# A change to a kernel

A Trainium2 kernel in raw Bass. Each change is traced through the code before it is run; then its result is given, and at the end why.

## The inputs

From the reference program:

~~~python
kernel_name = 'mk_gps_d2_gnn_r16_e1eab3'
~~~

The reference program's inputs, by name, type and shape:

~~~text
x: float32 [3125, 256]
src: int32 [50000]
dst: int32 [50000]
edge_weight: float32 [50000]
L0_gnn_W1: float32 [256, 256]
L0_gnn_b1: float32 [256]
L0_gnn_W2: float32 [256, 256]
L0_gnn_b2: float32 [256]
L0_mix_w_qkv: float32 [768, 256, 5]
L0_mix_bn_gamma: float32 [768]
L0_mix_bn_beta: float32 [768]
L0_mix_w_dw: float32 [768, 1, 5]
L0_mix_w_pw: float32 [768, 32, 1]
L0_mix_w_res: float32 [256, 512, 1]
L0_mix_b_res: float32 [256]
L0_ffn_Wr: float32 [256, 8]
L0_ffn_br: float32 [8]
L0_ffn_W1: float32 [8, 256, 512]
L0_ffn_b1: float32 [8, 512]
L0_ffn_W2: float32 [8, 512, 256]
L0_ffn_b2: float32 [8, 256]
L0_ffn_gamma: float32 [256]
L0_ffn_beta: float32 [256]
L1_gnn_W1: float32 [256, 1024]
L1_gnn_b1: float32 [1024]
L1_gnn_W2: float32 [1024, 256]
L1_gnn_b2: float32 [256]
L1_mix_kln_weight: float32 [8, 1, 32]
L1_mix_kln_bias: float32 [8, 1, 32]
L1_mix_vln_weight: float32 [8, 1, 32]
L1_mix_vln_bias: float32 [8, 1, 32]
L1_ffn_gate_w: float32 [256, 16]
L1_ffn_gate_b: float32 [16]
L1_ffn_w1: float32 [16, 256, 512]
L1_ffn_b1: float32 [16, 512]
L1_ffn_w2: float32 [16, 512, 256]
L1_ffn_b2: float32 [16, 256]
L1_ffn_gamma: float32 [256]
L1_ffn_beta: float32 [256]
~~~

## The kernel

This version passes the check below. Parts that the changes do not touch are left out, as marked.

~~~python
import math
from contextlib import ExitStack
import numpy as np
import concourse.bass as bass
from concourse import mybir
F32 = mybir.dt.float32
I32 = mybir.dt.int32
U32 = mybir.dt.uint32
BF16 = mybir.dt.bfloat16
ALU = mybir.AluOpType
ACT = mybir.ActivationFunctionType
AX = mybir.AxisListType
ds = bass.ds
P = 128
N = 3125
D = 256
KD = D // P
E = 50000
U = 5
T = -(-N // P)
NP = T * P
NI = T // U
TAIL = N - (T - 1) * P
assert T % U == 0
C = 4
GE = C * P
B = 4
G = -(-E // (GE * B)) * B
GB = G // B
W = 96
MAXR = -(-N // W)
NA = NP + P
BIG = 16384.0
CH = U * P
HALF = CH // 2
NCH = NP // CH
TD = 3 * D
KQ = TD // P
HID1 = 1024
F0, E0 = 512, 8
F1, E1 = 512, 16
TOPK = 2
TILES1 = (TOPK * N + E1 * (P - 1)) // P
PAIRS = -(-TILES1 // 2)
SLOTS = 2 * PAIRS * P
HC = 32
HEADS = D // HC
CAPACITY = float(math.ceil(N * 1.25 / E0))
NORMS = ("l0", "f0", "f0z", "l1", "f1", "f1z")
MAXNORM = float(np.float32(1.0 - 1e-5))
ATANH_MAX = math.atanh(MAXNORM)
TINY = 1e-30
class Asked:
    def __init__(self, engine, asked, answered):
        self.engine, self.asked, self.answered, self.n = engine, asked, answered, 0
    def ask(self, instruction):
        self.n += 1
        instruction.then_inc(self.asked, 1)
        self.engine.wait_ge(self.answered, self.n)
    def take(self):
        self.n += 1
        self.engine.wait_ge(self.asked, self.n)
    def give(self, instruction):
        instruction.then_inc(self.answered, 1)
class Chain:
    def __init__(self, engine, semaphore):
        self.engine, self.semaphore = engine, semaphore
        self.before, self.n, self.base = 0, 0, None
    def __call__(self, instruction):
        instruction.then_inc(self.semaphore, 1)
        self.n += 1
        at = self.before + self.n
        self.engine.wait_ge(self.semaphore, at if self.base is None else self.base + at)
    def enter(self, i, per):
        self.before, self.n, self.per, self.base = self.before + self.n, 0, per, i * per
    def leave(self, times):
        assert self.n == self.per, (self.n, self.per)
        self.before, self.n, self.base = self.before + self.per * times, 0, None
def kernel_body(nc, A, out):
    with ExitStack() as ctx:
        def sb(name, shape, dt=F32):
            return ctx.enter_context(nc.sbuf_tensor(name, shape, dt))
        semaphores = {}
        def S(name):
            if name not in semaphores:
                semaphores[name] = ctx.enter_context(nc.semaphore(name))
            return semaphores[name]
        X = sb("X", [P, T, D])
        big = sb("big", [P, KD * NP + (KD + 1) * NA])
        XNT = big[:, 0:KD * NP].rearrange("p (k n) -> p k n", k=KD)
        ACC = big[:, KD * NP:KD * NP + (KD + 1) * NA].rearrange("p (k n) -> p k n", k=KD + 1)
        MB = sb("MB", [P, T, D])
        ident = sb("ident", [P, P])
        iota = sb("iota", [P, W])
# ... lines 95 to 98 left out
        before = sb("before", [P, P])
        pcol = sb("pcol", [P, 2])
        tables = sb("tables", [P, 4, (G + 1) * C])
        def table(k):
            return tables[:, k, :].rearrange("p (g c) -> p g c", c=C)
# ... lines 104 to 111 left out
        idxs = sb("idxs", [P, U, C], I32)
# ... lines 113 to 119 left out
        NWORK = 20640
        work = sb("work", [P, NWORK])
        PS = ctx.enter_context(nc.psum_tensor("PS", [P, 8, 512], F32))
        xn_dram = nc.dram_tensor("xn_table", (NP, D), F32).ap()
        xe_dram = nc.dram_tensor("expert_rows", (SLOTS + TOPK * P, D), F32).ap()
        xs_dram = nc.dram_tensor("xs_table", (NP, D), F32).ap()
        def areas(*sizes, start=0):
            at, found = start, []
            for n in sizes:
                found.append(work[:, at:at + n])
                at += n
            assert at <= NWORK, at
            return found
        def v3(ap, b):
            return ap.rearrange("p (a b) -> p a b", b=b)
# ... lines 135 to 138 left out
        GATHER = B * C * D + 3 * C * W
# ... lines 140 to 183 left out
        e_w1 = big[:, 0:E1 * KD * F1].rearrange("p (e k f) -> p e k f", e=E1, k=KD)
        e_w2_, = areas(E1 * 4 * D)
        e_w2 = e_w2_.rearrange("p (e k f) -> p e k f", e=E1, k=4)
        FREE1 = E1 * 4 * D
        gate_, grow_ = areas(KD * E1, E1, start=GATHER)
        gate = v3(gate_, E1)
        lg_, o1_, o2_, cnt_, rk_, top_, topi_ = areas(*[T * E1] * 5, T * 8, T * 8, start=FREE1)
        lg, o1, o2, cnt, rk = (v3(a, E1) for a in (lg_, o1_, o2_, cnt_, rk_))
        top, topi = v3(top_, 8), v3(topi_, 8).bitcast(U32)
        sct_, = areas(3 * D, start=FREE1 + 5 * T * E1 + 16 * T)
        sct = v3(sct_, D)
        NTILE = 2 * PAIRS
        xs_, xt_, eh_, eht_, ys_, b3_, sel_, eji_, slots_ = areas(
            2 * D, 2 * D, 2 * F1, 2 * F1, 2 * D, (F1 + D) // 2, P, NTILE, 2 * T, start=FREE1)
        xs, xt, ys = v3(xs_, D), xt_.rearrange("p (s k n) -> p s k n", s=2, k=KD), v3(ys_, D)
        eh, eht = v3(eh_, F1), eht_.rearrange("p (s k n) -> p s k n", s=2, k=4)
        b3 = b3_.bitcast(BF16)
        sel = v3(sel_.bitcast(BF16), P)
        eji = eji_.bitcast(I32)
        slots = v3(slots_.bitcast(I32), T)
        wide = v3(eh_, E1)
        nt_, ts_, te_ = (st[:, :, :].rearrange("p a b -> p (a b)")[:, k * E1:(k + 1) * E1] for k in range(3))
        tflat = tables[:, :, :].rearrange("p a b -> p (a b)")
        bf_, bg_ = (tflat[:, k * (F1 + D):(k + 1) * (F1 + D)] for k in range(2))
        ej_ = tflat[:, 2 * (F1 + D):2 * (F1 + D) + NTILE]
        cmb_, gb1_ = areas(U * TOPK * D, 2 * D)
        cmb = cmb_.rearrange("p (u k d) -> p u k d", u=U, k=TOPK)
        gb1 = v3(gb1_, D)
        block = ctx.enter_context(nc.Block())
        def stage_end(eng, k):
            eng.drain().then_inc(S("stages"), 1)
            eng.wait_ge(S("stages"), 5 * k)
        def col(ap, t):
            return ap[:, ds(t, 1)]
        def tile_of(ap, t):
            return ap[:, ds(t, 1), :].rearrange("p a b -> p (a b)")
        def row(ap):
            return ap.rearrange("(a n) -> a n", a=1)
        full_groups, last_group = E // GE, E % GE
# ... lines 223 to 236 left out
        def root_of(fn, ap, scale=1.0):
            fn.take()
            fn.give(nc.scalar.activation(ap, ap, ACT.Sqrt, scale=scale))
# ... lines 240 to 293 left out
        def table_store(sp, s, dram):
            with sp.Fori(0, NI) as i:
                sp.wait_ge(S(s + "_mb"), i * U + U)
                sp.dma_start(dram.rearrange("(t p) d -> p t d", p=P)[:, ds(i * U, U), :],
                             MB[:, ds(i * U, U), :]).then_inc(S(s + "_table"), 16)
            sp.wait_ge(S(s + "_table"), 16 * NI)
        def gather_pool(pool, s, dram, r, b):
            for q in range(B):
                n = r * G + b * B + q
                nxt = (q + 1) % B
                pool.wait_ge(S(f"{s}_rows{nxt}"), (r * GB + b + (q + 1) // B) * (16 * C))
                nc.gpsimd.tensor_copy(idxs[:, nxt, :], tile_of(idx, b * B + q + 1)).then_inc(S(s + "_idxs"), 1)
                pool.wait_ge(S(s + "_sum"), n + 1)
                pool.wait_ge(S(s + "_idxs"), n + r + 1)
                nc.gpsimd.sem_inc(S("idxs_seen"), 1)
                for j in range(C):
                    nc.gpsimd.indirect_dma_start(
                        out=gath[:, q, j, :], out_offset=None, in_=dram,
                        in_offset=bass.IndirectOffsetOnAxis(ap=idxs[:, q, j:j + 1], axis=0),
                    ).then_inc(S(f"{s}_rows{q}"), 16)
        def first_indices(pool, s, r):
            pool.wait_ge(S(s + "_idxs"), r * (G + 1))
            nc.gpsimd.tensor_copy(idxs[:, 0, :], tile_of(idx, 0)).then_inc(S(s + "_idxs"), 1)
        def gather_pe(pe, s, r, b, q, degrees):
            n = r * G + b * B + q
            h = q % 2
            pe.wait_ge(S(s + "_oh"), r * (G + 1) + b * B + q + 1)
            pe.wait_ge(S(f"{s}_rows{q}"), (r * GB + b + 1) * (16 * C))
            pe.wait_ge(S(s + "_added"), n + 1)
            for k in range(KD):
                for j in range(C):
                    ins = nc.tensor.matmul(PS[:, 5 + h, k * W:(k + 1) * W], gath[:, q, j, k * P:(k + 1) * P],
                                           oh[:, h, j, :], start=j == 0, stop=j == C - 1)
            if degrees:
                for j in range(C):
                    ins = nc.tensor.matmul(PS[:, 5 + h, KD * W:(KD + 1) * W], ones16[:, :], oh16[:, h, j, :],
                                           start=j == 0, stop=j == C - 1)
            ins.then_inc(S(s + "_sum"), 1)
        def windows(s, g, h, weighted):
            for j in range(C):
                at = rel[:, ds(g, 1), j:j + 1].rearrange("p a c -> p (a c)")
                wt_j = ewt[:, ds(g, 1), j:j + 1].rearrange("p a c -> p (a c)")
                if weighted:
                    nc.vector.tensor_scalar(oh16[:, h, j, :], iota[:, :], at, None, ALU.is_equal)
                    ins = nc.vector.tensor_scalar(oh[:, h, j, :], iota[:, :], at, wt_j, ALU.is_equal, ALU.mult)
                else:
                    ins = nc.vector.tensor_scalar(oh[:, h, j, :], iota[:, :], at, None, ALU.is_equal)
            ins.then_inc(S(s + "_oh"), 1)
        def gather_dve(v, s, r, b, q, weighted, step=None):
            g = b * B + q
            planes = KD + 1 if weighted else KD
            windows(s, g + 1, (q + 1) % 2, weighted)
            if step:
                step(b, q)
            v.wait_ge(S(s + "_sum"), r * G + g + 1 + B)
            start = v.value_load(base[0:1, ds(g, 1)], min_val=0, max_val=N)
            into = ACC[:, 0:planes, ds(start, W)]
            nc.vector.tensor_tensor(into, into, v3(PS[:, 5 + q % 2, 0:planes * W], W), ALU.add)\
                .then_inc(S(s + "_added"), 1)
            v.wait_ge(S(s + "_added"), r * G + g + 1 + 2)
        def next_round(v, s, r):
            nc.vector.tensor_scalar(rel[:, 0:G, :], rel[:, 0:G, :], -float(W), None, ALU.add)\
                .then_inc(S(s + "_round"), 1)
            nc.vector.tensor_scalar(base[:, :], base[:, :], float(W), float(N), ALU.add, ALU.min)\
                .then_inc(S(s + "_round"), 1)
            v.wait_ge(S(s + "_round"), r * 2 + 2)
        def gather_pool_all(pool, s, dram):
            first_indices(pool, s, 0)
            with pool.Fori(0, GB) as b:
                gather_pool(pool, s, dram, 0, b)
            more = pool.value_load(rounds[0:1, 0:1], min_val=1, max_val=MAXR)
            with pool.If(more > 1):
                with pool.Fori(1, more) as r:
                    first_indices(pool, s, r)
                    with pool.Fori(0, GB) as b:
                        gather_pool(pool, s, dram, r, b)
        def gather_pe_all(pe, s, degrees, step):
            nc.tensor.sem_inc(S(s + "_sum"), B)
            with pe.Fori(0, GB) as b:
                for q in range(B):
                    gather_pe(pe, s, 0, b, q, degrees)
                    step(b, q)
            more = pe.value_load(rounds[0:1, 0:1], min_val=1, max_val=MAXR)
            with pe.If(more > 1):
                with pe.Fori(1, more) as r:
                    with pe.Fori(0, GB) as b:
                        for q in range(B):
                            gather_pe(pe, s, r, b, q, degrees)
# ... lines 382 to 396 left out
        def slot(u):
            return PS[:, u % 4, 0:D]
        def slot_free(t, u):
            return t + 1 + {0: 4, 4: 1}.get(u, 0)
        def bank(u):
            return PS[:, u, 0:D]
        def up_pe(pe, s, c, weights, rhs, at0, units):
            for m, w in enumerate(weights):
                for h in range(2):
                    n = m * 2 + h
                    pe.wait_ge(S(s + "_upfree"), at0 + n + 1)
                    for k in range(KD):
                        ins = nc.tensor.matmul(PS[:, 4 + n % 4, 0:HALF], w[k], rhs(k, c * CH + h * HALF),
                                               start=k == 0, stop=k == KD - 1)
                    ins.then_inc(S(s + "_up"), 1)
        def up_act(act, s, c, units, at0, func, bias, into):
            for m in range(units // 2):
                for h in range(2):
                    n = m * 2 + h
                    act.wait_ge(S(s + "_up"), at0 + n + 1)
                    nc.scalar.activation(into(m)[:, h * HALF:(h + 1) * HALF], PS[:, 4 + n % 4, 0:HALF], func,
                                         bias=bias(m)).then_inc(S(s + "_upfree"), 1)
        def epilogue_act(act, s):
            act.wait_ge(S("norms"), NORMS.index(s) + 1)
            with act.Fori(0, NI) as i:
                for u in range(U):
                    t = i * U + u
                    nc.scalar.activation(tile_of(MB, t), tile_of(MB, t), ACT.Identity, bias=col(nm, t),
                                         scale=col(rs, t)).then_inc(S("mbn"), 1)
        def epilogue_dve(v, ch, s, gb):
            with v.Fori(0, NI) as i:
                ch.enter(i, 3)
                v.wait_ge(S("mbn"), i * U + U + (0 if s == "f0z" else T))
                mb = MB[:, ds(i * U, U), :]
                xx = X[:, ds(i * U, U), :]
                ch(nc.vector.tensor_tensor(mb, mb, gb[:, 0:1, :].to_broadcast((P, U, D)), ALU.mult))
                ch(nc.vector.tensor_tensor(mb, mb, gb[:, 1:2, :].to_broadcast((P, U, D)), ALU.add))
                ch(nc.vector.tensor_tensor(xx, xx, mb, ALU.add))
                if s == "f1z":
                    v.sem_inc(S("x_final"), 1)
            ch.leave(NI)
        @block.sync
        def _(sp):
            def load(dst, src, name):
                sp.dma_start(dst, src).then_inc(S(name), 16)
# ... lines 442 to 496 left out
            stage_end(sp, 8)
            load(gate, A["f1_wg"].rearrange("(k p) e -> p k e", p=P), "w_gate")
            load(grow_[0:1, :], row(A["f1_bg"]), "w_gate")
            load(bf_[0:E1, 0:F1], A["f1_b1"], "w_gate")
            load(bf_[0:E1, F1:F1 + D], A["f1_b2"], "w_gate")
            stage_end(sp, 9)
            load(e_w1, A["f1_w1"].rearrange("e (k p) f -> p e k f", p=P), "w_f1")
            load(e_w2, A["f1_w2"].rearrange("e (k p) f -> p e k f", p=P), "w_f1")
            sp.wait_ge(S("f1_scattered"), 1)
            with sp.Fori(0, PAIRS + 1) as i:
                for k in range(2):
                    sp.wait_ge(S("f1_tx"), i * 2 + k + 1)
                    sp.dma_start(xs[:, k, :], xe_dram[ds((i * 2 + k) * P, P), :]).then_inc(S(f"f1_xs{k}"), 16)
            stage_end(sp, 10)
            load(gb1[:, 0, :], A["f1_gamma"].partition_broadcast(P), "w_f1n")
            load(gb1[:, 1, :], A["f1_beta"].partition_broadcast(P), "w_f1n")
            with sp.Fori(0, NI - 1) as i:
                sp.wait_ge(S("x_final"), i + 1)
                sp.dma_start(out[0:(T - U) * P, :].rearrange("(t p) d -> p t d", p=P)[:, ds(i * U, U), :],
                             X[:, ds(i * U, U), :]).then_inc(S("out"), 16)
            sp.wait_ge(S("x_final"), NI)
            sp.dma_start(out[(T - U) * P:(T - 1) * P, :].rearrange("(t p) d -> p t d", p=P),
                         X[:, T - U:T - 1, :]).then_inc(S("out"), 16)
            sp.dma_start(out[(T - 1) * P:N, :], X[0:TAIL, T - 1, :]).then_inc(S("out"), 16)
            sp.wait_ge(S("out"), 16 * (NI + 1))
        @block.gpsimd
        def _(pool):
# ... lines 524 to 565 left out
            stage_end(pool, 7)
            stage_end(pool, 8)
            stage_end(pool, 9)
            pool.wait_ge(S("slots_zero"), 16 * KD)
            with pool.Fori(0, T) as t:
                for k in range(TOPK):
                    pool.wait_ge(S("f1_sct"), t * TOPK + k + 1)
                    nc.gpsimd.tensor_copy(idxs[:, k, 0:1], slots[:, k, ds(t, 1)]).then_inc(S("f1_idxs"), 1)
                    pool.wait_ge(S("f1_idxs"), t * TOPK + k + 1)
                    pool.sem_inc(S("idxs_seen"), 1)
                    nc.gpsimd.indirect_dma_start(
                        out=xe_dram, out_offset=bass.IndirectOffsetOnAxis(ap=idxs[:, k, 0:1], axis=0),
                        in_=sct[:, k, :], in_offset=None).then_inc(S(f"f1_put{k}"), 16)
                    pool.wait_ge(S(f"f1_put{k}"), t * 16 + 16)
                    pool.sem_inc(S("f1_sct_free"), 1)
            nc.gpsimd.sem_inc(S("f1_scattered"), 1)
            nc.gpsimd.sem_inc(S("f1_ys_free"), 2)
            with pool.Fori(0, PAIRS) as i:
                for k in range(2):
                    pool.wait_ge(S("f1_ys"), i * 2 + k + 1)
                    pool.sem_inc(S("idxs_seen"), 1)
                    nc.gpsimd.dma_start(xe_dram[ds((i * 2 + k) * P, P), :], ys[:, k, :]).then_inc(S(f"f1_out{k}"), 16)
                for k in range(2):
                    pool.wait_ge(S(f"f1_out{k}"), i * 16 + 16)
# ... lines 590 to 593 left out
            with pool.Fori(0, NI) as i:
                for u in range(U):
                    t = i * U + u
                    pool.wait_ge(S("f1_cmb"), t + 1)
                    nc.gpsimd.tensor_copy(idxs[:, u, 0:TOPK], slots[:, :, ds(t, 1)].rearrange("p k a -> p (k a)"))\
                        .then_inc(S("f1_idxs"), 1)
                    pool.wait_ge(S("f1_idxs"), TOPK * T + t + 1)
                    pool.sem_inc(S("idxs_seen"), 1)
                    for k in range(TOPK):
                        nc.gpsimd.indirect_dma_start(
                            out=cmb[:, u, k, :], out_offset=None, in_=xe_dram,
                            in_offset=bass.IndirectOffsetOnAxis(ap=idxs[:, u, k:k + 1], axis=0),
                        ).then_inc(S(f"f1_got{u}"), 16)
        @block.scalar
        def _(act):
            fn = Asked(act, S("asked"), S("answered"))
# ... lines 610 to 616 left out
            act.wait_ge(S("gram"), 1)
            nc.scalar.activation(gram, PS[:, 5:7, 0:D], ACT.Copy).then_inc(S("gram_sb"), 1)
            root_of(fn, bnu)
            stage_end(act, 2)
            def mixer_relu(t):
                act.wait_ge(S("mix_conv"), t + 1)
                act.wait_ge(S("mix_hh"), t + 1)
                for j in range(KQ):
                    nc.scalar.activation(hh[:, 2 + j, :], PS[:, j // 4, (j % 4) * P:(j % 4 + 1) * P], ACT.Relu,
                                         bias=bnt[:, j:j + 1], scale=bns[:, j:j + 1]).then_inc(S("mix_h"), 1)
                act.wait_ge(S("mix_h"), t * KQ + KQ)
                nc.scalar.activation(hsq, hh[:, 2:8, :], ACT.Square)
# ... lines 629 to 710 left out
            fn.take()
            fn.give(nc.scalar.activation(sc[:, 1, :], sc[:, 0, :], ACT.Exp))
            stage_end(act, 9)
            with act.Fori(0, T) as t:
                for k in range(TOPK):
                    act.wait_ge(S("f1_sct_free"), t * TOPK + k + 1)
                    act.sem_inc(S("act_seen"), 1)
                    nc.scalar.activation(sct[:, k, :], tile_of(MB, t), ACT.Copy).then_inc(S("f1_sct"), 1)
            act.wait_ge(S("f1_scattered"), 1)
            def copy_xt(n, k):
                act.wait_ge(S("f1_tx"), n + 1 + 2)
                nc.scalar.activation(xt[:, k, :, :], v3(PS[:, k, 0:D], P), ACT.Copy).then_inc(S("f1_xt"), 1)
            for k in range(2):
                copy_xt(k, k)
            with act.Fori(0, PAIRS) as i:
                for k in range(2):
                    act.wait_ge(S("f1_h"), i * 2 + k + 1)
                    act.wait_ge(S("f1_th"), i * 2 + k + 1)
                    nc.scalar.activation(eh[:, k, :], PS[:, 2 + k, :], ACT.Relu).then_inc(S("f1_eh"), 1)
                for k in range(2):
                    copy_xt(i * 2 + 2 + k, k)
            stage_end(act, 10)
# ... lines 733 to 735 left out
        def _(pe):
# ... lines 737 to 743 left out
            nc.tensor.transpose(PS[0:1, 3, 0:G], gb2[:, 0:1], ident[0:G, 0:G])
            nc.tensor.transpose(PS[0:1, 3, P:P + G], gb2[:, 1:2], ident[0:G, 0:G]).then_inc(S("tab_t"), 1)
            stage_end(pe, 1)
            for m in range(KD):
# ... lines 748 to 775 left out
            def mixer_conv(t):
                for j in range(KQ):
                    for k in range(KD):
                        ins = nc.tensor.matmul(PS[:, j // 4, (j % 4) * P:(j % 4 + 1) * P],
                                               wc[:, k, j * P:(j + 1) * P], H0T[:, k, ds(t * P, P)],
                                               start=k == 0, stop=k == KD - 1)
                ins.then_inc(S("mix_conv"), 1)
# ... lines 783 to 866 left out
            def mixer1_pe(t, q):
                if q == 3:
                    pe.wait_ge(S("m1_z"), t + 1)
                    for m in range(KD):
                        nc.tensor.matmul(PS[:, 0, m * P:(m + 1) * P], zb[:, m * P:(m + 1) * P], zb[:, m * P:(m + 1) * P],
                                         start=False, stop=False, skip_group_check=True)
                        nc.tensor.matmul(PS[:, 2, m:m + 1], zb[:, m * P:(m + 1) * P], ones[:, 0:1],
                                         start=False, stop=False, skip_group_check=True)
                    nc.tensor.matmul(PS[:, 1, 0:D], ones[:, :], zb[:, 0:D],
                                     start=False, stop=False, skip_group_check=True).then_inc(S("m1_mm"), 1)
# ... lines 877 to 897 left out
                    ins.then_inc(S("g1_dn"), 1)
            stage_end(pe, 8)
            nc.tensor.sem_inc(S("f1_gate"), U)
            pe.wait_ge(S("w_gate"), 64)
            def gate_pe(i, u, t):
                pe.wait_ge(S("f1_stg"), t + 1)
                ins = nc.tensor.matmul(PS[:, u, D:D + E1], ones[0:1, :], grow_[0:1, :], start=True, stop=False)
                for k in range(KD):
                    ins = nc.tensor.matmul(PS[:, u, D:D + E1], stg2[:, u, k, :], gate[:, k, :],
                                           start=False, stop=k == KD - 1)
                ins.then_inc(S("f1_gate"), 1)
            ln_tiles_pe(pe, "f1", after=gate_pe)
            pe.wait_ge(S("f1_cnt"), 1)
            nc.tensor.matmul(PS[:, 5, 0:T * E1], before[:, :], cnt_, start=True, stop=True)
            nc.tensor.matmul(PS[:, 6, 0:T * E1], ones[:, :], cnt_, start=True, stop=True).then_inc(S("f1_rank"), 1)
            stage_end(pe, 9)
            pe.wait_ge(S("w_f1"), 32)
            pe.wait_ge(S("f1_b3"), 1)
            def transpose_x(n, k):
                pe.wait_ge(S(f"f1_xs{k}"), 16 + (n - k) * 8)
                for m in range(KD):
                    ins = nc.tensor.transpose(PS[:, k, m * P:(m + 1) * P], xs[:, k, m * P:(m + 1) * P], ident[:, :])
                ins.then_inc(S("f1_tx"), 1)
            nc.tensor.sem_inc(S("f1_tx"), 2)
            nc.tensor.sem_inc(S("f1_th"), 2)
            nc.tensor.sem_inc(S("f1_y"), 2)
            for k in range(2):
                transpose_x(k, k)
            with pe.Fori(0, PAIRS) as i:
                for k in range(2):
                    n = i * 2 + k
                    pe.wait_ge(S("f1_xt"), n + 1)
                    pe.wait_ge(S("f1_sel"), n + 1)
                    e = pe.value_load(eji[0:1, ds(n, 1)], min_val=0, max_val=E1 - 1)
                    nc.tensor.matmul(PS[:, 2 + k, :], sel[0:96, k, :], b3[0:96, 0:F1], start=True, stop=False)
                    for m in range(KD):
                        ins = nc.tensor.matmul(PS[:, 2 + k, :], xt[:, k, m, :],
                                               e_w1[:, ds(e, 1), m, :].rearrange("p a f -> p (a f)"),
                                               start=False, stop=m == KD - 1)
                    ins.then_inc(S("f1_h"), 1)
                for k in range(2):
                    n = i * 2 + k
                    pe.wait_ge(S("f1_eh"), n + 1)
                    for m in range(4):
                        ins = nc.tensor.transpose(PS[:, 4 + k, m * P:(m + 1) * P], eh[:, k, m * P:(m + 1) * P], ident[:, :])
                    ins.then_inc(S("f1_th"), 1)
                    if k == 0:
                        for q in range(2):
                            transpose_x(i * 2 + 2 + q, q)
                for k in range(2):
                    n = i * 2 + k
                    e = pe.value_load(eji[0:1, ds(n, 1)], min_val=0, max_val=E1 - 1)
                    pe.wait_ge(S("f1_ht"), n + 1)
                    nc.tensor.matmul(PS[:, 6 + k, 0:D], sel[0:96, k, :], b3[0:96, F1:F1 + D], start=True, stop=False)
                    for m in range(4):
                        ins = nc.tensor.matmul(PS[:, 6 + k, 0:D], eht[:, k, m, :],
                                               e_w2[:, ds(e, 1), m, :].rearrange("p a f -> p (a f)"),
                                               start=False, stop=m == 3)
                    ins.then_inc(S("f1_y"), 1)
            stage_end(pe, 10)
        @block.vector
        def _(v):
# ... lines 960 to 1112 left out
            R = lambda k, n=E0: r0[0:1, k, 0:n]
# ... lines 1114 to 1234 left out
            def gate_dve(i, u, t):
                v.wait_ge(S("f1_free"), t + 1 + U)
                v.wait_ge(S("f1_gate"), t + 1)
                nc.vector.tensor_copy(stg2[:, u, :, :], XNT[:, :, ds(t * P, P)]).then_inc(S("f1_stg"), 1)
                v.wait_ge(S("f1_gate"), t + 1 + U)
                nc.vector.tensor_copy(tile_of(lg, t), PS[:, u, D:D + E1]).then_inc(S("f1_lg"), 1)
# ... lines 1241 to 1255 left out
            def by_node(ap):
                return ap.rearrange("p (t a) -> p t a", a=1).to_broadcast((P, T, E1))
            def by_expert(ap, n=T):
                return ap.rearrange("p (a e) -> p a e", a=1).to_broadcast((P, n, E1))
# ... lines 1260 to 1284 left out
                ch(nc.vector.tensor_scalar(sc[:, 7, 0:1], pcol[:, 0:1], float(SLOTS + k * P), None, ALU.add))
                ch(nc.vector.scalar_tensor_tensor(out=slot_f, in0=sc[:, 6, :], scalar=sc[:, 7, 0:1], in1=slot_f,
                                                  op0=ALU.mult, op1=ALU.add))
            v.wait_ge(S("w_gate"), 64)
            stage_end(v, 9)
            for k in range(TOPK):
                ch(nc.vector.tensor_copy(slots[:, k, :], sc[:, 4 + k, :]))
            v.sem_inc(S("f1_sct_free"), 2)
            jj = iota[:, 0:NTILE].rearrange("p (j a) -> p j a", a=1).to_broadcast((P, NTILE, E1))
            ch(nc.vector.tensor_tensor(wide, by_expert(te_, NTILE), jj, ALU.is_le))
            ch(nc.vector.tensor_reduce(out=ej_[:, 0:NTILE], in_=wide, axis=AX.X, op=ALU.add))
            ch(nc.vector.tensor_scalar(ej_[:, 0:NTILE], ej_[:, 0:NTILE], float(E1 - 1), None, ALU.min))
            ch(nc.vector.tensor_copy(eji[:, 0:NTILE], ej_[:, 0:NTILE]))
            ch(nc.vector.memset(b3[0:96, :], 0.0))
            for k in range(3):
                ch(nc.vector.tensor_copy(b3[32 * k:32 * k + E1, :], bf_[0:E1, :]))
                if k < 2:
                    ch(nc.vector.tensor_copy(bg_[0:E1, :], b3[32 * k:32 * k + E1, :]))
                    ch(nc.vector.tensor_tensor(bf_[0:E1, :], bf_[0:E1, :], bg_[0:E1, :], ALU.subtract))
            ch(nc.vector.tensor_scalar(pcol[:, 1:2], pcol[:, 0:1], 32.0, -32.0, ALU.is_ge, ALU.mult))
            ch(nc.vector.tensor_tensor(sc[:, 7, 0:1], pcol[:, 0:1], pcol[:, 1:2], ALU.add))
            ch(nc.vector.tensor_scalar(pcol[:, 1:2], pcol[:, 0:1], 64.0, -32.0, ALU.is_ge, ALU.mult))
            ch(nc.vector.tensor_tensor(pcol[:, 1:2], pcol[:, 1:2], sc[:, 7, 0:1], ALU.add))
            v.sem_inc(S("f1_b3"), 1)
            v.wait_ge(S("f1_scattered"), 1)
            with v.Fori(0, PAIRS) as i:
                for k in range(2):
                    n = i * 2 + k
                    v.wait_ge(S("f1_y"), n + 1)
                    nc.vector.tensor_scalar(sel[0:96, k, :], ej_[0:96, ds(n, 1)].to_broadcast((96, P)),
                                            pcol[0:96, 1:2], None, ALU.is_equal).then_inc(S("f1_sel"), 1)
                for k in range(2):
                    n = i * 2 + k
                    v.wait_ge(S("f1_th"), n + 1 + 2)
                    nc.vector.tensor_copy(eht[:, k, :, :], v3(PS[:, 4 + k, :], P)).then_inc(S("f1_ht"), 1)
                for k in range(2):
                    n = i * 2 + k
                    v.wait_ge(S("f1_y"), n + 1 + 2)
                    v.wait_ge(S("f1_ys_free"), n + 1)
                    nc.vector.tensor_copy(ys[:, k, :], PS[:, 6 + k, 0:D]).then_inc(S("f1_ys"), 1)
            stage_end(v, 10)
            nc.vector.sem_inc(S("f1_cmb"), U)
            with v.Fori(0, NI) as i:
                for k in range(TOPK):
                    for u in range(U):
                        t = i * U + u
                        if k == 0:
                            v.wait_ge(S(f"f1_got{u}"), i * 32 + 32)
                        ins = nc.vector.scalar_tensor_tensor(out=tile_of(MB, t), in0=cmb[:, u, k, :],
                                                             scalar=col((p1, p2)[k], t), in1=tile_of(MB, t),
                                                             op0=ALU.mult, op1=ALU.add)
# ... lines 1336 to 1343 left out
def kernel(**inputs):
# ... lines 1345 to 1348 left out
    pointwise = a["L0_mix_w_pw"][channels, :, 0].reshape(TD // HC, HC, HC).transpose(0, 2, 1).reshape(TD, HC)
    def by_partition(v):
        return np.swapaxes(v.reshape(*v.shape[:-1], -1, P), -1, -2)
    laid = {
# ... lines 1353 to 1360 left out
        "g1_w1": a["L1_gnn_W1"], "g1_b1": by_partition(a["L1_gnn_b1"]), "g1_w2": a["L1_gnn_W2"], "g1_b2": a["L1_gnn_b2"],
        "m1_kw": by_partition(a["L1_mix_kln_weight"].reshape(-1)), "m1_kb": by_partition(a["L1_mix_kln_bias"].reshape(-1)),
        "m1_vw": a["L1_mix_vln_weight"].reshape(-1), "m1_vb": a["L1_mix_vln_bias"].reshape(-1),
        "f1_wg": a["L1_ffn_gate_w"], "f1_bg": a["L1_ffn_gate_b"], "f1_w1": a["L1_ffn_w1"], "f1_b1": a["L1_ffn_b1"],
        "f1_w2": a["L1_ffn_w2"], "f1_b2": a["L1_ffn_b2"], "f1_gamma": a["L1_ffn_gamma"], "f1_beta": a["L1_ffn_beta"],
    }
    laid = {k: np.ascontiguousarray(v) for k, v in laid.items()}
    nc = bacc.Bacc("TRN2", target_bir_lowering=False, num_devices=1)
    dram = {k: nc.dram_tensor(f"in_{k}", v.shape, mybir.dt.from_np(v.dtype), kind="ExternalInput").ap()
            for k, v in laid.items()}
    out = nc.dram_tensor("out_x", (N, D), F32, kind="ExternalOutput").ap()
# ... lines 1372 to 1375 left out
~~~

## The check

Each version is built for the chip and then run in the instruction-level simulator with its race detector on. The run must end, and the outputs must be finite and agree with the reference within bounds. A version can fail by a data race, a semaphore race, a deadlock, NaN or inf, wrong values, a read of memory that it has not written, or a refusal by the build. The simulator fills memory that was never written with NaN and refuses most reads of bytes that still belong to an earlier tile.

## Change 1, to the kernel above

~~~diff
--- before.py
+++ after.py
@@ -185,27 +185,30 @@
         e_w2_, = areas(E1 * 4 * D)
         e_w2 = e_w2_.rearrange("p (e k f) -> p e k f", e=E1, k=4)
         FREE1 = E1 * 4 * D
+        WAIT = -(-(GATHER + (KD + 1) * E1) // (4 * D))
         gate_, grow_ = areas(KD * E1, E1, start=GATHER)
         gate = v3(gate_, E1)
         lg_, o1_, o2_, cnt_, rk_, top_, topi_ = areas(*[T * E1] * 5, T * 8, T * 8, start=FREE1)
         lg, o1, o2, cnt, rk = (v3(a, E1) for a in (lg_, o1_, o2_, cnt_, rk_))
         top, topi = v3(top_, 8), v3(topi_, 8).bitcast(U32)
-        sct_, = areas(3 * D, start=FREE1 + 5 * T * E1 + 16 * T)
+        sct_, = areas(U * D, start=FREE1 + 2048)
         sct = v3(sct_, D)
         NTILE = 2 * PAIRS
-        xs_, xt_, eh_, eht_, ys_, b3_, sel_, eji_, slots_ = areas(
-            2 * D, 2 * D, 2 * F1, 2 * F1, 2 * D, (F1 + D) // 2, P, NTILE, 2 * T, start=FREE1)
+        xs_, w1s_, ht_, b3_, sel_, eji_, slots_, b1s_, b1t_ = areas(
+            2 * D, 2 * KD * F1, 2 * 4 * P, D // 2, P, NTILE + 2, 2 * T, 8, 4 * E1, start=FREE1)
+        tflat = tables[:, :, :].rearrange("p a b -> p (a b)")
+        b2f, b2g = tflat[:, 0:D], tflat[:, D:2 * D]
+        ej_ = tflat[:, 2 * D:2 * D + NTILE + 2]
+        xt_, ys_ = tflat[:, 0:2 * D], tflat[:, 2 * D + NTILE + 2:4 * D + NTILE + 2]
         xs, xt, ys = v3(xs_, D), xt_.rearrange("p (s k n) -> p s k n", s=2, k=KD), v3(ys_, D)
-        eh, eht = v3(eh_, F1), eht_.rearrange("p (s k n) -> p s k n", s=2, k=4)
+        w1s, ht = w1s_.rearrange("p (s k f) -> p s k f", s=2, k=KD), ht_.rearrange("p (s m n) -> p s m n", s=2, m=4)
+        b1s, b1t = v3(b1s_, 4), v3(b1t_, 4)
         b3 = b3_.bitcast(BF16)
         sel = v3(sel_.bitcast(BF16), P)
         eji = eji_.bitcast(I32)
         slots = v3(slots_.bitcast(I32), T)
-        wide = v3(eh_, E1)
+        wide = v3(w1s_[:, 0:(NTILE + 2) * E1], E1)
         nt_, ts_, te_ = (st[:, :, :].rearrange("p a b -> p (a b)")[:, k * E1:(k + 1) * E1] for k in range(3))
-        tflat = tables[:, :, :].rearrange("p a b -> p (a b)")
-        bf_, bg_ = (tflat[:, k * (F1 + D):(k + 1) * (F1 + D)] for k in range(2))
-        ej_ = tflat[:, 2 * (F1 + D):2 * (F1 + D) + NTILE]
         cmb_, gb1_ = areas(U * TOPK * D, 2 * D)
         cmb = cmb_.rearrange("p (u k d) -> p u k d", u=U, k=TOPK)
         gb1 = v3(gb1_, D)
@@ -312,7 +315,9 @@
                         in_offset=bass.IndirectOffsetOnAxis(ap=idxs[:, q, j:j + 1], axis=0),
                     ).then_inc(S(f"{s}_rows{q}"), 16)
         def first_indices(pool, s, r):
-            pool.wait_ge(S(s + "_idxs"), r * (G + 1))
+            if not isinstance(r, int):
+                pool.wait_ge(S(s + "_idxs"), r * (G + 1))
+                pool.sem_inc(S("idxs_seen"), 1)
             nc.gpsimd.tensor_copy(idxs[:, 0, :], tile_of(idx, 0)).then_inc(S(s + "_idxs"), 1)
         def gather_pe(pe, s, r, b, q, degrees):
             n = r * G + b * B + q
@@ -497,11 +502,12 @@
             stage_end(sp, 8)
             load(gate, A["f1_wg"].rearrange("(k p) e -> p k e", p=P), "w_gate")
             load(grow_[0:1, :], row(A["f1_bg"]), "w_gate")
-            load(bf_[0:E1, 0:F1], A["f1_b1"], "w_gate")
-            load(bf_[0:E1, F1:F1 + D], A["f1_b2"], "w_gate")
+            load(b2f[0:E1, :], A["f1_b2"], "w_gate")
+            load(e_w2[:, WAIT:E1, :, :], A["f1_w2"].rearrange("e (k p) f -> p e k f", p=P)[:, WAIT:E1, :, :], "w_f1")
             stage_end(sp, 9)
+            load(b1t, A["f1_b1"].rearrange("e p m -> p e m"), "w_b1")
             load(e_w1, A["f1_w1"].rearrange("e (k p) f -> p e k f", p=P), "w_f1")
-            load(e_w2, A["f1_w2"].rearrange("e (k p) f -> p e k f", p=P), "w_f1")
+            load(e_w2[:, 0:WAIT, :, :], A["f1_w2"].rearrange("e (k p) f -> p e k f", p=P)[:, 0:WAIT, :, :], "w_f1")
             sp.wait_ge(S("f1_scattered"), 1)
             with sp.Fori(0, PAIRS + 1) as i:
                 for k in range(2):
@@ -566,23 +572,28 @@
             stage_end(pool, 7)
             stage_end(pool, 8)
             stage_end(pool, 9)
+            pool.wait_ge(S("f1_slots"), 1)
             pool.wait_ge(S("slots_zero"), 16 * KD)
-            with pool.Fori(0, T) as t:
-                for k in range(TOPK):
-                    pool.wait_ge(S("f1_sct"), t * TOPK + k + 1)
-                    nc.gpsimd.tensor_copy(idxs[:, k, 0:1], slots[:, k, ds(t, 1)]).then_inc(S("f1_idxs"), 1)
-                    pool.wait_ge(S("f1_idxs"), t * TOPK + k + 1)
+            with pool.Fori(0, NI) as i:
+                for u in range(U):
+                    t = i * U + u
+                    pool.wait_ge(S("f1_sct"), t + 1)
+                    pool.wait_ge(S(f"f1_rows{u}"), i * (16 * TOPK))
+                    nc.gpsimd.tensor_copy(idxs[:, u, 0:TOPK], slots[:, :, ds(t, 1)].rearrange("p k a -> p (k a)"))\
+                        .then_inc(S("f1_idxs"), 1)
+                    pool.wait_ge(S("f1_idxs"), t + 1)
                     pool.sem_inc(S("idxs_seen"), 1)
-                    nc.gpsimd.indirect_dma_start(
-                        out=xe_dram, out_offset=bass.IndirectOffsetOnAxis(ap=idxs[:, k, 0:1], axis=0),
-                        in_=sct[:, k, :], in_offset=None).then_inc(S(f"f1_put{k}"), 16)
-                    pool.wait_ge(S(f"f1_put{k}"), t * 16 + 16)
-                    pool.sem_inc(S("f1_sct_free"), 1)
+                    for k in range(TOPK):
+                        nc.gpsimd.indirect_dma_start(
+                            out=xe_dram, out_offset=bass.IndirectOffsetOnAxis(ap=idxs[:, u, k:k + 1], axis=0),
+                            in_=sct[:, u, :], in_offset=None).then_inc(S(f"f1_rows{u}"), 16)
+            for u in range(U):
+                pool.wait_ge(S(f"f1_rows{u}"), NI * 16 * TOPK)
             nc.gpsimd.sem_inc(S("f1_scattered"), 1)
             nc.gpsimd.sem_inc(S("f1_ys_free"), 2)
             with pool.Fori(0, PAIRS) as i:
                 for k in range(2):
-                    pool.wait_ge(S("f1_ys"), i * 2 + k + 1)
+                    pool.wait_ge(S("f1_ys"), i * 2 + k + 1 + 2)
                     pool.sem_inc(S("idxs_seen"), 1)
                     nc.gpsimd.dma_start(xe_dram[ds((i * 2 + k) * P, P), :], ys[:, k, :]).then_inc(S(f"f1_out{k}"), 16)
                 for k in range(2):
@@ -597,13 +608,13 @@
                     pool.wait_ge(S("f1_cmb"), t + 1)
                     nc.gpsimd.tensor_copy(idxs[:, u, 0:TOPK], slots[:, :, ds(t, 1)].rearrange("p k a -> p (k a)"))\
                         .then_inc(S("f1_idxs"), 1)
-                    pool.wait_ge(S("f1_idxs"), TOPK * T + t + 1)
+                    pool.wait_ge(S("f1_idxs"), T + t + 1)
                     pool.sem_inc(S("idxs_seen"), 1)
                     for k in range(TOPK):
                         nc.gpsimd.indirect_dma_start(
                             out=cmb[:, u, k, :], out_offset=None, in_=xe_dram,
                             in_offset=bass.IndirectOffsetOnAxis(ap=idxs[:, u, k:k + 1], axis=0),
-                        ).then_inc(S(f"f1_got{u}"), 16)
+                        ).then_inc(S(f"f1_rows{u}"), 16)
         @block.scalar
         def _(act):
             fn = Asked(act, S("asked"), S("answered"))
@@ -711,11 +722,11 @@
             fn.take()
             fn.give(nc.scalar.activation(sc[:, 1, :], sc[:, 0, :], ACT.Exp))
             stage_end(act, 9)
-            with act.Fori(0, T) as t:
-                for k in range(TOPK):
-                    act.wait_ge(S("f1_sct_free"), t * TOPK + k + 1)
+            with act.Fori(0, NI) as i:
+                for u in range(U):
+                    act.wait_ge(S(f"f1_rows{u}"), i * (16 * TOPK))
                     act.sem_inc(S("act_seen"), 1)
-                    nc.scalar.activation(sct[:, k, :], tile_of(MB, t), ACT.Copy).then_inc(S("f1_sct"), 1)
+                    nc.scalar.activation(sct[:, u, :], tile_of(MB, i * U + u), ACT.Copy).then_inc(S("f1_sct"), 1)
             act.wait_ge(S("f1_scattered"), 1)
             def copy_xt(n, k):
                 act.wait_ge(S("f1_tx"), n + 1 + 2)
@@ -725,8 +736,11 @@
             with act.Fori(0, PAIRS) as i:
                 for k in range(2):
                     act.wait_ge(S("f1_h"), i * 2 + k + 1)
-                    act.wait_ge(S("f1_th"), i * 2 + k + 1)
-                    nc.scalar.activation(eh[:, k, :], PS[:, 2 + k, :], ACT.Relu).then_inc(S("f1_eh"), 1)
+                    act.wait_ge(S("f1_y"), i * 2 + k + 1)
+                    for m in range(4):
+                        ins = nc.scalar.activation(ht[:, k, m, :], PS[:, 2 + k, m * P:(m + 1) * P], ACT.Relu,
+                                                   bias=b1s[:, k, m:m + 1])
+                    ins.then_inc(S("f1_ht"), 1)
                 for k in range(2):
                     copy_xt(i * 2 + 2 + k, k)
             stage_end(act, 10)
@@ -911,7 +925,7 @@
             nc.tensor.matmul(PS[:, 5, 0:T * E1], before[:, :], cnt_, start=True, stop=True)
             nc.tensor.matmul(PS[:, 6, 0:T * E1], ones[:, :], cnt_, start=True, stop=True).then_inc(S("f1_rank"), 1)
             stage_end(pe, 9)
-            pe.wait_ge(S("w_f1"), 32)
+            pe.wait_ge(S("w_f1"), 48)
             pe.wait_ge(S("f1_b3"), 1)
             def transpose_x(n, k):
                 pe.wait_ge(S(f"f1_xs{k}"), 16 + (n - k) * 8)
@@ -919,7 +933,6 @@
                     ins = nc.tensor.transpose(PS[:, k, m * P:(m + 1) * P], xs[:, k, m * P:(m + 1) * P], ident[:, :])
                 ins.then_inc(S("f1_tx"), 1)
             nc.tensor.sem_inc(S("f1_tx"), 2)
-            nc.tensor.sem_inc(S("f1_th"), 2)
             nc.tensor.sem_inc(S("f1_y"), 2)
             for k in range(2):
                 transpose_x(k, k)
@@ -927,30 +940,23 @@
                 for k in range(2):
                     n = i * 2 + k
                     pe.wait_ge(S("f1_xt"), n + 1)
-                    pe.wait_ge(S("f1_sel"), n + 1)
-                    e = pe.value_load(eji[0:1, ds(n, 1)], min_val=0, max_val=E1 - 1)
-                    nc.tensor.matmul(PS[:, 2 + k, :], sel[0:96, k, :], b3[0:96, 0:F1], start=True, stop=False)
-                    for m in range(KD):
-                        ins = nc.tensor.matmul(PS[:, 2 + k, :], xt[:, k, m, :],
-                                               e_w1[:, ds(e, 1), m, :].rearrange("p a f -> p (a f)"),
-                                               start=False, stop=m == KD - 1)
+                    pe.wait_ge(S("f1_w"), n + 1)
+                    for m in range(4):
+                        for j in range(KD):
+                            ins = nc.tensor.matmul(PS[:, 2 + k, m * P:(m + 1) * P], w1s[:, k, j, m * P:(m + 1) * P],
+                                                   xt[:, k, j, :], start=j == 0, stop=j == KD - 1)
                     ins.then_inc(S("f1_h"), 1)
                 for k in range(2):
-                    n = i * 2 + k
-                    pe.wait_ge(S("f1_eh"), n + 1)
-                    for m in range(4):
-                        ins = nc.tensor.transpose(PS[:, 4 + k, m * P:(m + 1) * P], eh[:, k, m * P:(m + 1) * P], ident[:, :])
-                    ins.then_inc(S("f1_th"), 1)
-                    if k == 0:
-                        for q in range(2):
-                            transpose_x(i * 2 + 2 + q, q)
+                    transpose_x(i * 2 + 2 + k, k)
                 for k in range(2):
                     n = i * 2 + k
                     e = pe.value_load(eji[0:1, ds(n, 1)], min_val=0, max_val=E1 - 1)
                     pe.wait_ge(S("f1_ht"), n + 1)
-                    nc.tensor.matmul(PS[:, 6 + k, 0:D], sel[0:96, k, :], b3[0:96, F1:F1 + D], start=True, stop=False)
+                    pe.wait_ge(S("f1_sel"), n + 1)
+                    pe.wait_ge(S("f1_ys"), n + 1)
+                    nc.tensor.matmul(PS[:, 6 + k, 0:D], sel[0:96, k, :], b3[0:96, :], start=True, stop=False)
                     for m in range(4):
-                        ins = nc.tensor.matmul(PS[:, 6 + k, 0:D], eht[:, k, m, :],
+                        ins = nc.tensor.matmul(PS[:, 6 + k, 0:D], ht[:, k, m, :],
                                                e_w2[:, ds(e, 1), m, :].rearrange("p a f -> p (a f)"),
                                                start=False, stop=m == 3)
                     ins.then_inc(S("f1_y"), 1)
@@ -1289,39 +1295,50 @@
             stage_end(v, 9)
             for k in range(TOPK):
                 ch(nc.vector.tensor_copy(slots[:, k, :], sc[:, 4 + k, :]))
-            v.sem_inc(S("f1_sct_free"), 2)
-            jj = iota[:, 0:NTILE].rearrange("p (j a) -> p j a", a=1).to_broadcast((P, NTILE, E1))
-            ch(nc.vector.tensor_tensor(wide, by_expert(te_, NTILE), jj, ALU.is_le))
-            ch(nc.vector.tensor_reduce(out=ej_[:, 0:NTILE], in_=wide, axis=AX.X, op=ALU.add))
-            ch(nc.vector.tensor_scalar(ej_[:, 0:NTILE], ej_[:, 0:NTILE], float(E1 - 1), None, ALU.min))
-            ch(nc.vector.tensor_copy(eji[:, 0:NTILE], ej_[:, 0:NTILE]))
+            v.sem_inc(S("f1_slots"), 1)
+            jj = iota[:, 0:NTILE + 2].rearrange("p (j a) -> p j a", a=1).to_broadcast((P, NTILE + 2, E1))
+            ch(nc.vector.tensor_tensor(wide, by_expert(te_, NTILE + 2), jj, ALU.is_le))
+            ch(nc.vector.tensor_reduce(out=ej_[:, 0:NTILE + 2], in_=wide, axis=AX.X, op=ALU.add))
+            ch(nc.vector.tensor_scalar(ej_[:, 0:NTILE + 2], ej_[:, 0:NTILE + 2], float(E1 - 1), None, ALU.min))
+            ch(nc.vector.tensor_copy(eji[:, 0:NTILE + 2], ej_[:, 0:NTILE + 2]))
             ch(nc.vector.memset(b3[0:96, :], 0.0))
             for k in range(3):
-                ch(nc.vector.tensor_copy(b3[32 * k:32 * k + E1, :], bf_[0:E1, :]))
+                ch(nc.vector.tensor_copy(b3[32 * k:32 * k + E1, :], b2f[0:E1, :]))
                 if k < 2:
-                    ch(nc.vector.tensor_copy(bg_[0:E1, :], b3[32 * k:32 * k + E1, :]))
-                    ch(nc.vector.tensor_tensor(bf_[0:E1, :], bf_[0:E1, :], bg_[0:E1, :], ALU.subtract))
+                    ch(nc.vector.tensor_copy(b2g[0:E1, :], b3[32 * k:32 * k + E1, :]))
+                    ch(nc.vector.tensor_tensor(b2f[0:E1, :], b2f[0:E1, :], b2g[0:E1, :], ALU.subtract))
             ch(nc.vector.tensor_scalar(pcol[:, 1:2], pcol[:, 0:1], 32.0, -32.0, ALU.is_ge, ALU.mult))
             ch(nc.vector.tensor_tensor(sc[:, 7, 0:1], pcol[:, 0:1], pcol[:, 1:2], ALU.add))
             ch(nc.vector.tensor_scalar(pcol[:, 1:2], pcol[:, 0:1], 64.0, -32.0, ALU.is_ge, ALU.mult))
             ch(nc.vector.tensor_tensor(pcol[:, 1:2], pcol[:, 1:2], sc[:, 7, 0:1], ALU.add))
             v.sem_inc(S("f1_b3"), 1)
             v.wait_ge(S("f1_scattered"), 1)
+            v.wait_ge(S("w_f1"), 48)
+            v.wait_ge(S("w_b1"), 16)
+            def expert_weights(n, k):
+                e = v.value_load(eji[0:1, ds(n, 1)], min_val=0, max_val=E1 - 1)
+                nc.vector.tensor_copy(b1s[:, k, :], tile_of(b1t, e))
+                nc.vector.tensor_copy(w1s_[:, k * KD * F1:(k + 1) * KD * F1],
+                                      e_w1[:, ds(e, 1), :, :].rearrange("p a k f -> p (a k f)")).then_inc(S("f1_w"), 1)
+            def pick_bias(n, k):
+                nc.vector.tensor_scalar(sel[0:96, k, :], ej_[0:96, ds(n, 1)].to_broadcast((96, P)),
+                                        pcol[0:96, 1:2], None, ALU.is_equal).then_inc(S("f1_sel"), 1)
+            for k in range(2):
+                expert_weights(k, k)
+                pick_bias(k, k)
+            nc.vector.sem_inc(S("f1_ys"), 2)
             with v.Fori(0, PAIRS) as i:
                 for k in range(2):
                     n = i * 2 + k
-                    v.wait_ge(S("f1_y"), n + 1)
-                    nc.vector.tensor_scalar(sel[0:96, k, :], ej_[0:96, ds(n, 1)].to_broadcast((96, P)),
-                                            pcol[0:96, 1:2], None, ALU.is_equal).then_inc(S("f1_sel"), 1)
-                for k in range(2):
-                    n = i * 2 + k
-                    v.wait_ge(S("f1_th"), n + 1 + 2)
-                    nc.vector.tensor_copy(eht[:, k, :, :], v3(PS[:, 4 + k, :], P)).then_inc(S("f1_ht"), 1)
+                    v.wait_ge(S("f1_h"), n + 1)
+                    v.wait_ge(S("f1_ht"), n + 1)
+                    expert_weights(n + 2, k)
                 for k in range(2):
                     n = i * 2 + k
                     v.wait_ge(S("f1_y"), n + 1 + 2)
                     v.wait_ge(S("f1_ys_free"), n + 1)
                     nc.vector.tensor_copy(ys[:, k, :], PS[:, 6 + k, 0:D]).then_inc(S("f1_ys"), 1)
+                    pick_bias(n + 2, k)
             stage_end(v, 10)
             nc.vector.sem_inc(S("f1_cmb"), U)
             with v.Fori(0, NI) as i:
@@ -1329,7 +1346,7 @@
                     for u in range(U):
                         t = i * U + u
                         if k == 0:
-                            v.wait_ge(S(f"f1_got{u}"), i * 32 + 32)
+                            v.wait_ge(S(f"f1_rows{u}"), (NI + i + 1) * 16 * TOPK)
                         ins = nc.vector.scalar_tensor_tensor(out=tile_of(MB, t), in0=cmb[:, u, k, :],
                                                              scalar=col((p1, p2)[k], t), in1=tile_of(MB, t),
                                                              op0=ALU.mult, op1=ALU.add)
@@ -1361,7 +1378,7 @@
         "g1_w1": a["L1_gnn_W1"], "g1_b1": by_partition(a["L1_gnn_b1"]), "g1_w2": a["L1_gnn_W2"], "g1_b2": a["L1_gnn_b2"],
         "m1_kw": by_partition(a["L1_mix_kln_weight"].reshape(-1)), "m1_kb": by_partition(a["L1_mix_kln_bias"].reshape(-1)),
         "m1_vw": a["L1_mix_vln_weight"].reshape(-1), "m1_vb": a["L1_mix_vln_bias"].reshape(-1),
-        "f1_wg": a["L1_ffn_gate_w"], "f1_bg": a["L1_ffn_gate_b"], "f1_w1": a["L1_ffn_w1"], "f1_b1": a["L1_ffn_b1"],
+        "f1_wg": a["L1_ffn_gate_w"], "f1_bg": a["L1_ffn_gate_b"], "f1_w1": a["L1_ffn_w1"], "f1_b1": by_partition(a["L1_ffn_b1"]),
         "f1_w2": a["L1_ffn_w2"], "f1_b2": a["L1_ffn_b2"], "f1_gamma": a["L1_ffn_gamma"], "f1_beta": a["L1_ffn_beta"],
     }
     laid = {k: np.ascontiguousarray(v) for k, v in laid.items()}
~~~

### Trace

1. The diff, hunk by hunk.
 - Layout: adds `WAIT`; `sct` becomes U buffers at `FREE1 + 2048`; `eh`, `eht` and `bf_`/`bg_` go; `w1s`, `ht`, `b1s`, `b1t` and `b2f`/`b2g` arrive; `xt` and `ys` move into `tables`; `NTILE + 2` expert entries.
 - `first_indices`: a wait only for a loop round, plus an `idxs_seen` increment.
 - SP: `w_gate` loads change; `e_w2` is loaded in two parts on `w_f1`; `b1t` on `w_b1`.
 - Pool: scatter over five slots with `f1_rows{u}`; `f1_ys` offset by 2; `f1_idxs` base T; the combine gathers count on `f1_rows{u}`.
 - ACT: five-slot `sct`; ReLU with bias into `ht`.
 - PE: `w_f1` at 48; the first matmul gives a transposed hidden tile in banks 2 and 3; the hidden transposes go.
 - DVE: `f1_slots`, the bias table, `expert_weights`, `pick_bias`, new waits.
 - Host: `f1_b1` laid by partition.

2. Space in `work`. T = 25, TILES1 = (6250 + 2032) // 128 = 64, PAIRS = 32, NTILE = 64. FREE1 = 16·4·256 = 16384. `xs` 512 to 16896, `w1s` 2048 to 18944, `ht` 1024 to 19968, `b3` 128 to 20096, `sel` 128 to 20224, `eji` 66 to 20290, `slots` 50 to 20340, `b1s` 8 to 20348, `b1t` 64 to 20412. NWORK is 20640, so 228 words (912 bytes) remain per partition and the assertion holds.

3. Space in `tables`. G = 25·4 = 100, so `tflat` has 4·101·4 = 1616 words. `ys_` ends at 1024 + 66 = 1090. `ej_` is 512:578 and `ys_` is 578:1090, which are disjoint. `xt_` is 0:512 over `b2f` and `b2g`. Can ACT write `xt` while DVE still splits the bias? ACT's `copy_xt` waits `f1_tx` at n + 3, two of which are seeded; the third comes from `transpose_x`, which PE issues after `pe.wait_ge(S("f1_b3"), 1)`. DVE raises `f1_b3` after chained, completed instructions. That order holds.

4. `sct` is 18432:19712, over `w1s` slot 1 (17920:18944) and `ht` (18944:19968). `wide` is 66·16 = 1056 words, 16896:17952, below 18432. `slots` starts at 20290, past `sct`. `expert_weights` is first issued after `v.wait_ge(S("f1_scattered"), 1)`, and Pool raises that only after all five `f1_rows{u}` reach 5·32 = 160. The overlap with `top`/`topi` (18384:18784) is separated by `stage_end(..., 9)`, since `sct` is written after it.

5. The early `e_w2` part. GATHER = 4096 + 1152 = 5248; gate and `grow_` end at 5296; 5296 / 1024 rounds up to WAIT = 6, so the early load starts at word 6144 and clears them. It ends at 16384, where `lg` starts. Whether `ln_tiles_*` touch 6144:16384 during this stage lies in lines left out.

6. `w_f1` counts: the early `e_w2`, `e_w1` and the late `e_w2` are three loads of 16, total 48. PE and DVE both wait for 48. `w_b1` is one load, and DVE waits 16. Both match.

7. `w_gate` counts. The stage 8 loads on SP are now `load(gate, ...)`, `load(grow_[0:1, :], ...)` and `load(b2f[0:E1, :], A["f1_b2"], "w_gate")`. `load` does `.then_inc(S(name), 16)`, so these give 3·16 = 48. Before, the two bias loads made it four, 64. Who waits? PE has `pe.wait_ge(S("w_gate"), 64)` just after `stage_end(pe, 8)`, and DVE has `v.wait_ge(S("w_gate"), 64)` before `stage_end(v, 9)`. Neither line is in the diff. Does the added `e_w2` load fill the gap? Its name is `"w_f1"`, so it does not.

8. Could a left-out line supply another 16? In the passing version the four printed loads reach exactly 64, and both waits ask 64. An additional hidden increment would let the old PE wait pass before one of its printed loads had landed; a DMA's full count is what shows its data present, and the Trainium skill's DMA page says an intermediate count does not tell which bytes have landed. The exact match of four loads with 64 makes a hidden one implausible, and no hunk adds any.

9. Follow the stuck wait. PE stops at 48 < 64 before `ln_tiles_pe(pe, "f1", after=gate_pe)`, so no matmul raises `f1_gate` beyond the seed U = 5. In `gate_dve` for t = 0, `v.wait_ge(S("f1_gate"), t + 1 + U)` needs 6 and gets none. PE never reaches `stage_end(pe, 9)`, so `stages` cannot reach 45. SP can issue its stage 8 loads and then waits at `stage_end(sp, 9)`; ACT and Pool stop there at the latest. SP's only later loads come after that barrier and none is on `w_gate`. Nothing can release PE.

10. The remaining places, briefly. Pool's `f1_ys` with the DVE seed of 2: the first tile waits 3, met by the first real copy. PE waits `f1_ys` n + 1, so bank 6 is first written under the seed and rewritten for n = 2 only at 3, after the bank-6 copy. Its `f1_sel` is seeded by two real `pick_bias` calls, and the last trip's n + 2 = 65 is inside 66 entries. `f1_idxs`: scatter gives T = 25 and combine waits 25 + t + 1, consistent. Combine's `f1_rows{u}` at (5 + i + 1)·32 follows 160 from the scatter, consistent.

11. Does `first_indices` at round 0 lose an order? Its removed wait was for value 0, which was always met.

12. ReLU writes `ht` after `f1_y` n + 1, seeded with 2: for n = 2 it needs 3, the second matmul of tile 0, so `ht` slot 0 has been read. `b1s` is rewritten after `f1_ht` n + 1, after the reader. The bias operand is a `[P, 1]` column, legal on ScalarE. These later places are reached only past the stuck wait.

13. Weighing. The `w_gate` shortfall is certain on every schedule: 48 supplied, 64 awaited on two engines, with no later source. It stops stage 8, before the new expert loop runs. An earlier clash of the early `e_w2` load with unseen stage 8 code remains only a possibility. The forecast is a hang at `pe.wait_ge(S("w_gate"), 64)`.

Verdict before the run: it deadlocks (chance of passing: 3 in 100).

### Result

The version deadlocked.

~~~text
DeadlockException: Deadlock detected!
simulate(): machine quiescent with 5 timeline(s) still parked — deadlock:
  The program has branches, so an instruction said to be still to come may never run.
  Core 0: PE is stuck at I-3749 (EventSemaphore): w_gate (Sem119) is 48 and must be >= 64. Everything found on this core that adds to it has run; SP I-207 (DMACopy, kernel.py:446) is the last in program order.
  Core 0: ACT is stuck at I-8061 (FusedRegOps, just before kernel.py:293): f1_tp (Sem202) is 0 and must be >= 6. PE I-3749 (EventSemaphore) would add 5, but PE is stuck at it; 5 more instructions would add to it.
  Core 0: PL is stuck at I-908 (EventSemaphore): stages (Sem106) is 42 and must be >= 45. PE I-3812 (Drain, just after kernel.py:926) would add 1, but comes 42 instructions after I-3749, where PE is stuck; 7 more instructions would add to it.
  Core 0: SP is stuck at I-211 (DMACopy, kernel.py:446): stages (Sem106) is 42 and must be >= 45. PL I-1063 (Drain) would add 1, but comes 69 instructions after I-908, where PL is stuck; 7 more instructions would add to it.
  Core 0: DVE is stuck at I-8382 (FusedRegOps, just before kernel.py:248): f1_tp (Sem202) is 0 and must be >= 1. PE I-3749 (EventSemaphore) would add 5, but PE is stuck at it; 5 more instructions would add to it.
~~~

## Trying a fix

Step 7 found this fault: `w_gate` (Sem119) is 48 on the PE line, three loads of 16, against the awaited 64. The merged bias load set it off. The ACT and DVE lines wait on `f1_tp`, behind PE. Both 64s, PE's and DVE's, must become 48.

~~~diff
--- before.py
+++ after.py
@@ -913,5 +913,5 @@
             stage_end(pe, 8)
             nc.tensor.sem_inc(S("f1_gate"), U)
-            pe.wait_ge(S("w_gate"), 64)
+            pe.wait_ge(S("w_gate"), 48)
             def gate_pe(i, u, t):
                 pe.wait_ge(S("f1_stg"), t + 1)
@@ -1292,5 +1292,5 @@
                 ch(nc.vector.scalar_tensor_tensor(out=slot_f, in0=sc[:, 6, :], scalar=sc[:, 7, 0:1], in1=slot_f,
                                                   op0=ALU.mult, op1=ALU.add))
-            v.wait_ge(S("w_gate"), 64)
+            v.wait_ge(S("w_gate"), 48)
             stage_end(v, 9)
             for k in range(TOPK):
~~~

With both waits at 48 each still covers every `w_gate` load in full, so `gate`, `grow_` and `b2f` have landed when they are read. No space changes. The risk is what the hang hid: the early `e_w2` load beside left-out stage 8 code, and scatters into `xe_dram` that no longer wait for one another. The printed counts of the expert loop agree, so a pass is more likely than not. Chance of passing: 72 in 100.

The patched version passed the check.

The run confirms that 48 releases both engines and that no second fault shows in the check; the patched version was not run on a chip. The patch cures the fault: both waits still demand three full loads. It adds no order and gives up no part of the change. The forecast's "merged bias load" is wrong: no load was merged. The `f1_b2` load stayed on `w_gate`, and the `f1_b1` load moved to `w_b1` and past `stage_end(sp, 9)`. The forecast's scatters that "no longer wait for one another" is too wide: a slot's next scatters follow `pool.wait_ge(S(f"f1_rows{u}"), i * (16 * TOPK))`.

## Why change 1 failed

The rule comes from the code: a wait is met only if the increments of that semaphore reach its value, and each `load` adds 16. Before the change four loads met both waits exactly, which protected the readers of `gate`, `grow_` and the biases.

A chip would hang as well (not run): the Trainium skill's debugging page names unsatisfiable semaphore waits as a cause of hangs.

The trace in hindsight. Step 7 decided it, and step 9 followed the consequence. Step 9 illustrates the block with `gate_dve`'s `f1_gate` wait, but the message parks DVE earlier, on `f1_tp`, in a left-out part.

Step 8 inferred that no hidden load adds to `w_gate`; the message confirms that every adder found has run. Step 5 left open whether the early `e_w2` load meets unseen stage 8 code. The patched version keeps that load and passes, so the check finds no clash. The closures in steps 10 to 12 name no fault, and the same lines pass in the patched version; that settles nothing for the chip.

To carry over. When a change drops, merges or renames loads on a shared semaphore, multiply the remaining loads by 16 and compare that with every wait on the name, including waits on other engines that the diff leaves untouched.
